# A change to a kernel

A Trainium2 kernel in raw Bass. Each change is traced through the code before it is run; then its result is given, and at the end why.

## The inputs

From the reference program:

~~~python
kernel_name = 'mk_metaformer_d1_conv_nchw384_r4_fc019b'
~~~

The reference program's inputs, by name, type and shape:

~~~text
x: float32 [1, 96, 48, 48]
L0_conv_w_qkv: float32 [288, 96]
L0_conv_b_qkv: float32 [288]
L0_conv_w_dw: float32 [288, 1, 3, 3]
L0_conv_b_dw: float32 [288]
L0_conv_w_proj: float32 [96, 96]
L0_conv_b_proj: float32 [96]
L0_conv_temperature: float32 [8, 1, 1]
L0_conv_a1: float32 [1]
L0_conv_a2: float32 [1]
L0_conv_a3: float32 [1]
L0_conv_a4: float32 [1]
L0_ffn_gate_w: float32 [96, 4]
L0_ffn_gate_b: float32 [4]
L0_ffn_w1: float32 [4, 96, 384]
L0_ffn_b1: float32 [4, 384]
L0_ffn_w2: float32 [4, 384, 96]
L0_ffn_b2: float32 [4, 96]
~~~

## The kernel

This version passes the check below. Parts that the changes do not touch are left out, as marked.

~~~python
import concourse.bass as bass
from concourse import mybir
from contextlib import ExitStack
F32 = mybir.dt.float32
F32R = mybir.dt.float32r
BF16 = mybir.dt.bfloat16
I32 = mybir.dt.int32
ALU = mybir.AluOpType
ACT = mybir.ActivationFunctionType
AX = mybir.AxisListType
C = 96
IMG = 48
TOK = IMG * IMG
POOL = IMG // 2
PIX = POOL * POOL
PAD = POOL + 2
HEADS = 8
DH = C // HEADS
KEEP = (DH // 2, DH * 2 // 3, DH * 3 // 4, DH * 4 // 5)
E = 4
HID = 4 * C
HT = HID // 128
NH = E * HT
CH = 384
NCH = TOK // CH
TPC = CH // 128
NT = TOK // 128
HALF = NCH // 2
NPAIR = NH // 2
LAG = 2
IDLE = (0, 0, 0, 0, 0, 0, 0, 0)
BY_SCALAR = (1, 4)
QKV_BANKS = (0, 1, 2, 3, 6, 7)
TURN_AT = 5
HB = 3
BANK = 512
TB = PIX // C
HP = PIX // 2
P_QKV = 0
P_PROJ = P_QKV + 3 * C
P_GATE = P_PROJ + C
P_DW = P_GATE + E
P_SPLIT = P_DW + 27
P_BDW = P_SPLIT
P_BPROJ = P_BDW + 3
P_TEMP = P_BPROJ + 1
P_A = P_TEMP + 1
P_B2 = P_A + 4
P_END = P_B2 + E
K_ID = 0
K_BLK = K_ID + 128
K_TRI = K_BLK + C
K_TRIE = K_TRI + DH * DH
K_END = K_TRIE + E * E
QKV_ORDER = [(g, c) for half in range(2) for g in (2, 1, 0) for c in range(half * HALF, (half + 1) * HALF)]
def finished(q, first):
    if first:
        return {3: (0, 1), 4: (2,), 5: (3,)}.get(q, ())
    return tuple(e for e in range(E) if (HT * e + HT - 1) // 2 == q)
def build(nc, x, xt, par, b1, w1, w2, const, sel, out):
    ctx = ExitStack()
    with ctx:
        def sb(name, shape, dt=F32):
            return ctx.enter_context(nc.sbuf_tensor(name, shape, dt))
        def sem(name):
            return ctx.enter_context(nc.semaphore(name))
        psum = ctx.enter_context(nc.psum_tensor("psum", [128, 8 * BANK], F32))
        def bank(b, rows=C, cols=BANK, at=0):
            return psum[0:rows, b * BANK + at:b * BANK + at + cols]
        xs = sb("xs", [C, TOK])
        pars = sb("pars", [C + 1, P_END])
# ... lines 72 to 74 left out
        sel_b = sb("sel_b", [128, E * C], BF16)
# ... lines 76 to 87 left out
        xn = sb("xn", [C, TOK])
        xn_hi = sb("xn_hi", [C + 1, TOK], F32R)
        xn_lo = sb("xn_lo", [C + 1, TOK], F32R)
# ... lines 91 to 132 left out
        g8 = sb("g8", [128, NT * 2 * E])
        vprod = sb("vprod", [C, 2 * PIX])
        gs = sb("gs", [128, NT * E])
        gm = sb("gm", [128, NT])
        ge = sb("ge", [128, NT * E])
        gcmp = sb("gcmp", [128, NT * E * E])
        grank = sb("grank", [128, NT * E])
        gate = sb("gate", [128, NT * E])
        gparts = sb("gparts", [128, NT * 3 * E], BF16)
        gateT = sb("gateT", [128, TOK], BF16)
        gb = sb("gb", [C, 2 * CH])
        hf = sb("hf", [128, 2 * 2 * CH])
        h_hi = sb("h_hi", [128, HB * 2 * CH], F32R)
        h_lo = sb("h_lo", [128, HB * 2 * CH], F32R)
        yg = sb("yg", [C, 2 * CH])
        x_in = sem("x_in")
        xt_in = [sem(f"xt_in{i}") for i in range(2)]
        sel_in = sem("sel_in")
        par_in, cst_in, w1_in, w2_in = sem("par_in"), sem("cst_in"), sem("w1_in"), sem("w2_in")
        ones_set = sem("ones_set")
# ... lines 153 to 161 left out
        ln = [{n: sem(f"ln{i}_{n}") for n in
               ("stats", "rstd", "by_vector", "by_scalar", "turned", "hi", "lo")} for i in range(2)]
        x2T_done = sem("x2T_done")
        gate_split = sem("gate_split")
# ... lines 166 to 175 left out
        x2_ready = [sem("x2_ready_vector"), sem("x2_ready_gpsimd")]
        gscore_done, gscore_copied, gsub_done, gexp_done, gparts_done = (
            sem("gscore_done"), sem("gscore_copied"), sem("gsub_done"), sem("gexp_done"), sem("gparts_done"))
        gT_done, gT_copied = sem("gT_done"), sem("gT_copied")
        l1_done, gelu_done, h_split, l2_done = sem("l1_done"), sem("gelu_done"), sem("h_split"), sem("l2_done")
        gb_done, gb_copied, y_gated, acc_done = sem("gb_done"), sem("gb_copied"), sem("y_gated"), sem("acc_done")
        out_done = sem("out_done")
        block = ctx.enter_context(nc.Block())
        def padded(g):
            return pooled[:, g * PAD * PAD:(g + 1) * PAD * PAD].rearrange("p (a b) -> p a b", b=PAD)
        def tap(g, t, r0=0, rows=POOL):
            dy, dx = divmod(t, 3)
            return padded(g)[:, r0 + dy:r0 + dy + rows, dx:dx + POOL]
        def grid(ap):
            return ap.rearrange("p (a b) -> p a b", b=POOL)
        def turn_bank(i, c):
            return c % 2 if i == 1 and c < HALF else 4 + c % 2
        def tap_of(t, ap, b):
            dy, dx = divmod(t, 3)
            r = b * POOL // 2 + dy
            return ap[:, :].rearrange("p (a b) -> p a b", b=PAD)[:, r:r + POOL // 2, dx:dx + POOL]
        def x2_views(b, y):
            xv = xs[:, b * TOK // 2:(b + 1) * TOK // 2].rearrange("p (a y b x) -> p y a b x", y=2, b=POOL, x=2)
            return xv[:, y], grid(pr[:, b * HP:(b + 1) * HP]).unsqueeze(3).broadcast_to([C, POOL // 2, POOL, 2])
        def cols(ap, c, n=CH):
            return ap[:, bass.ds(c * n, n)]
        @block.sync
        def _(sp):
            hw = NT // 2 * C
            sp.dma_start(xT[:, 0:hw], xt[:, 0:hw]).then_inc(xt_in[0], 16)
            sp.dma_start(pars[:, :], par).then_inc(par_in, 16)
            sp.dma_start(w1s[0:C, :].rearrange("p (e h) -> p e h", e=E),
                         w1.rearrange("e d h -> d e h")).then_inc(w1_in, 16)
            sp.dma_start(w1s[C:C + 1, :], b1).then_inc(w1_in, 16)
            sp.dma_start(w2s[:, :].rearrange("p (j d) -> p j d", d=C),
                         w2.rearrange("e (t p) d -> p (e t) d", p=128)).then_inc(w2_in, 16)
            with sp.Fori(0, NCH) as c:
                sp.wait_ge(acc_done, c * E + E)
                sp.dma_start(out[:, bass.ds(c * CH, CH)], cols(xs, c)).then_inc(out_done, 16)
            sp.wait_ge(out_done, 16 * NCH)
        @block.gpsimd
        def _(pool):
            def low(dst, src, hi, done):
                return pool.tensor_tensor(dst, src, hi.bitcast(F32), ALU.subtract).then_inc(done, 1)
            pool.memset(pooled[:, :], 0.0).then_inc(ones_set, 1)
            pool.wait_ge(ones_set, 1)
            pool.memset(xn_hi[C:C + 1, :].bitcast(F32), 1.0).then_inc(lastrow_set, 1)
            pool.memset(xn_lo[C:C + 1, :].bitcast(F32), 0.0).then_inc(lastrow_set, 1)
            pool.wait_ge(lastrow_set, 2)
            pool.wait_ge(par_in, 16)
# ... lines 226 to 229 left out
            def low_diagonal(t):
                w = P_DW + 9 + t
                pool.tensor_scalar(diag_lo[:, t * C:(t + 1) * C], ident[0:C, 0:C],
                                   par_lo[0:C, w:w + 1].bitcast(F32), None, ALU.mult).then_inc(diag_set, 1)
            for t in range(5):
                low_diagonal(t)
            for c in range(NCH):
                pool.wait_ge(ln[0]["hi"], c + 1)
                low(cols(xn_lo, c)[0:C], cols(xn, c), cols(xn_hi, c)[0:C], ln[0]["lo"])
            for t in range(5, 9):
# ... lines 240 to 242 left out
            for t in range(1, 9):
# ... lines 244 to 246 left out
                pool.tensor_tensor(vc[:, :], vc[:, :], vprod[:, (t % 2) * PIX:(t % 2 + 1) * PIX],
                                   ALU.add).then_inc(v_ready, 1)
            pool.wait_ge(w_split, 2)
            low(w1_lo[:, :], w1s[:, :], w1_hi[:, :], w_split)
            pool.wait_ge(w_split, 3)
            low(w2_lo[:, :], w2s[:, :], w2_hi[:, :], w_split)
            pool.wait_ge(w_split, 4)
            pool.wait_ge(gate_split, 1)
            low(gate_r[:, E:2 * E], pars[:, P_GATE:P_GATE + E], gate_r[:, 0:E], gate_split)
            pool.wait_ge(gate_split, 2)
            pool.wait_ge(x_in, 16)
            pool.wait_ge(proj_ready, 2)
            for y in range(2):
                xv, pv = x2_views(1, y)
                pool.tensor_tensor(xv, xv, pv, ALU.add).then_inc(x2_ready[1], 1)
            for c in range(NCH):
                pool.wait_ge(ln[1]["hi"], c + 1)
                low(cols(xn_lo, c)[0:C], cols(xn, c), cols(xn_hi, c)[0:C], ln[1]["lo"])
            pool.wait_ge(ln[1]["lo"], NCH)
            pool.memset(gateT[:, :].bitcast(F32), 0.0).then_inc(ones_set, 1)
            pool.memset(sel_b[:, :].bitcast(F32), 0.0).then_inc(sel_set, 1)
            pool.wait_ge(sel_set, 1)
            pool.wait_ge(ones_set, 2)
            pool.wait_ge(sel_in, 16)
            pool.tensor_copy(sel_b[0:3 * E, :], sels[:, :]).then_inc(sel_set, 1)
            pool.wait_ge(sel_set, 2)
            for c in range(NCH):
                for e in range(E):
                    pool.wait_ge(y_gated, c * E + e + 1)
                    if e:
                        pool.wait_ge(acc_done, c * E + e)
                    pool.tensor_tensor(cols(xs, c), cols(xs, c), cols(yg, e % 2), ALU.add).then_inc(acc_done, 1)
        @block.scalar
        def _(act):
# ... lines 281 to 285 left out
            act.wait_ge(cst_in, 16)
            act.activation(ident_b[:, :], ident, ACT.Copy).then_inc(ident_set, 1)
            act.wait_ge(par_in, 16)
            act.activation(par_hi[:, :], pars[:, 0:P_SPLIT], ACT.Copy).then_inc(par_split, 1)
            act.activation(gate_r[:, 0:E], pars[:, P_GATE:P_GATE + E], ACT.Copy).then_inc(gate_split, 1)
            for t in range(9):
                w = P_DW + 9 + t
                act.activation(diag_hi[:, t * C:(t + 1) * C], ident[0:C, 0:C], ACT.Copy,
                               scale=pars[0:C, w:w + 1]).then_inc(diag_set, 1)
            def normalise(i, c, src):
                act.wait_ge(ln[i]["rstd"], c // HALF + 1)
                for k in range(c * TPC, (c + 1) * TPC):
                    act.activation(xnT[:, k * C:(k + 1) * C], src(k), ACT.Identity, scale=seed[:, k:k + 1],
                                   bias=nmr[:, k:k + 1]).then_inc(ln[i]["by_scalar"], 1)
            def take(i, c):
                act.wait_ge(ln[i]["turned"], c + 1)
                act.activation(cols(xn_hi, c)[0:C], bank(turn_bank(i, c), cols=CH), ACT.Copy)
                act.activation(cols(xn, c), bank(turn_bank(i, c), cols=CH), ACT.Copy).then_inc(ln[i]["hi"], 1)
# ... lines 304 to 311 left out
            def v_product(t):
                w = pars[0:C, P_DW + 18 + t:P_DW + 19 + t]
                if t == 0:
                    act.activation(grid(vc[:, :]), tap(2, t), ACT.Identity, scale=w,
                                   bias=pars[0:C, P_BDW + 2:P_BDW + 3]).then_inc(vprod_done, 1)
                else:
                    if t >= 3:
                        act.wait_ge(v_ready, t - 2)
                    act.activation(grid(vprod[:, (t % 2) * PIX:(t % 2 + 1) * PIX]), tap(2, t), ACT.Copy,
                                   scale=w).then_inc(vprod_done, 1)
# ... lines 322 to 337 left out
            for g in (1, 0):
                for b in range(2):
                    act.wait_ge(qkT_done, 2 * (1 - g) + b + 1)
                    act.activation(qkT[:, g * PIX + b * HP:g * PIX + (b + 1) * HP],
                                   bank(4 + 2 * g + b, cols=HP), ACT.Copy).then_inc(qkT_copied, 1)
            v_product(7)
            v_product(8)
            act.wait_ge(nmax_done, 1)
            act.activation(ex[:, :], sc[:, :], ACT.Exp, bias=nmax[:, 0:1]).then_inc(exp_done, 1)
            for b in range(2):
                act.wait_ge(av_done, b + 1)
                act.activation(go[:, b * HP:(b + 1) * HP], bank(6 + b, cols=HP), ACT.Gelu).then_inc(gelu_o, 1)
            for b in range(2):
                act.wait_ge(proj_done, b + 1)
                act.activation(pr[:, b * HP:(b + 1) * HP], bank(b, cols=HP), ACT.Identity,
                               bias=pars[0:C, P_BPROJ:P_BPROJ + 1]).then_inc(proj_ready, 1)
            x2_tile = lambda k: bank(2 + k // TPC, 128, C, at=k % TPC * C)
            normalise(1, BY_SCALAR[0], x2_tile)
            for c in range(HALF):
                take(1, c)
            normalise(1, BY_SCALAR[1], x2_tile)
            def gates(c, q, first=False):
                for e in finished(q, first):
                    act.wait_ge(gb_done, c * E + e + 1)
                    if not (first and e < 2):
                        act.wait_ge(y_gated, c * E + e - 1)
                    act.activation(cols(gb, e % 2), bank(6 + e % 2, cols=CH), ACT.Copy).then_inc(gb_copied, 1)
            def chunk(c, first=False):
                for p in range(NPAIR):
                    act.wait_ge(l1_done, c * NPAIR + p + 1)
                    if not (first and p < 2):
                        act.wait_ge(h_split, 2 * (c * NPAIR + p - 1))
                    act.activation(cols(hf, p % 2, 2 * CH).rearrange("p (j n) -> p j n", n=CH),
                                   psum[:, (p % 2) * 2 * BANK:(p % 2 + 1) * 2 * BANK]
                                   .rearrange("p (j n) -> p j n", n=BANK)[:, :, 0:CH],
                                   ACT.Gelu).then_inc(gelu_done, 1)
                    if first and p == 0:
                        for d in range(HALF, NCH):
                            take(1, d)
                    if first and p == 2:
                        act.wait_ge(gscore_done, 1)
                        act.activation(g8[:, :], bank(7, 128, NT * 2 * E), ACT.Copy).then_inc(gscore_copied, 1)
                    if first and p == 3:
                        act.wait_ge(gsub_done, 1)
                        act.activation(ge[:, :], gs[:, :], ACT.Exp).then_inc(gexp_done, 1)
                    if first and p == 4:
                        act.wait_ge(ones_set, 2)
                        for b in range(3):
                            act.wait_ge(gT_done, b + 1)
                            act.activation(gateT[0:3 * E, b * 768:(b + 1) * 768],
                                           psum[0:3 * E, (6 + b % 2) * BANK:(6 + b % 2) * BANK + 384].bitcast(BF16),
                                           ACT.Copy).then_inc(gT_copied, 1)
                    if p >= LAG:
                        gates(c, p - LAG, first)
                    elif not first:
                        gates(c - 1, p - LAG + NPAIR)
            chunk(0, True)
            with act.Fori(1, NCH) as c:
                chunk(c)
            for q in range(NPAIR - LAG, NPAIR):
                gates(NCH - 1, q)
        @block.vector
        def _(dve):
            chain = [0]
            def link(ins, meanwhile=None):
                chain[0] += 1
                ins.then_inc(dve_chain, 1)
                if meanwhile:
                    meanwhile()
                dve.wait_ge(dve_chain, chain[0])
# ... lines 408 to 420 left out
            def ln_vector(i, eps, src, ready):
                done = ln[i]["stats"]
                moments = mv[:, :].rearrange("p (t k) -> p t k", k=2)
                halves = [range(h * NT // 2, (h + 1) * NT // 2) for h in range(2)]
                by_vector = [[k for k in tiles if k // TPC not in BY_SCALAR] for tiles in halves]
                def statistics(k):
                    ready(k)
                    dve.bn_stats(stats[:, k * 6:(k + 1) * 6], src(k)).then_inc(done, 1)
                def normalise(k):
                    dve.tensor_scalar(xnT[:, k * C:(k + 1) * C], src(k), mv[:, 2 * k:2 * k + 1],
                                      seed[:, k:k + 1], ALU.subtract, ALU.mult).then_inc(ln[i]["by_vector"], 1)
                for k in halves[0]:
                    statistics(k)
                for half, tiles in enumerate(halves):
                    z = slice(tiles[0], tiles[-1] + 1)
                    for k in tiles:
                        dve.wait_ge(done, k + 1)
                        ins = dve.bn_aggr(mv[:, 2 * k:2 * k + 2], stats[:, k * 6:(k + 1) * 6])
                    waiting = [(statistics, k) for k in halves[1]] if half == 0 else \
                        [(normalise, k) for k in by_vector[0]]
                    steps = iter(waiting)
                    def meanwhile():
                        for work, k in steps:
                            work(k)
                            break
                    link(ins, meanwhile)
                    link(dve.tensor_scalar(var[:, z], moments[:, z, 1], eps, None, ALU.add))
                    link(rsqrt(seed[:, z], var[:, z], nhalf[:, z], newton[:, z], newton2[:, z], meanwhile))
                    dve.scalar_tensor_tensor(nmr[:, z], moments[:, z, 0], -1.0, seed[:, z], ALU.mult,
                                             ALU.mult).then_inc(ln[i]["rstd"], 1)
                for k in by_vector[1]:
                    normalise(k)
            def x_arrives(k):
                if k % (NT // 2) == 0:
                    dve.wait_ge(xt_in[k // (NT // 2)], 16)
# ... lines 456 to 505 left out
            dve.tensor_tensor(att_blk[:, :].rearrange("p (h d) -> p h d", d=DH),
                              att[:, :].unsqueeze(1).broadcast_to([C, HEADS, DH]),
                              cst[0:C, K_BLK:K_BLK + C].rearrange("p (h d) -> p h d", d=DH),
                              ALU.mult).then_inc(att_ready, 1)
            dve.wait_ge(attT_done, 1)
            dve.tensor_copy(attT[:, :], bank(4, cols=C)).then_inc(attT_copied, 1)
            dve.wait_ge(x_in, 16)
            dve.wait_ge(proj_ready, 1)
            for y in range(2):
                xv, pv = x2_views(0, y)
                dve.tensor_tensor(xv, xv, pv, ALU.add).then_inc(x2_ready[0], 1)
            def x2_arrives(k):
                if k % TPC == 0:
                    dve.wait_ge(x2T_done, k // TPC + 1)
            ln_vector(1, 1e-5, lambda k: bank(2 + k // TPC, 128, C, at=k % TPC * C), x2_arrives)
            g3 = lambda t: t[:, :].rearrange("p (t e) -> p t e", e=E)
            per_e = lambda t: t[:, :].unsqueeze(2).broadcast_to([128, NT, E])
            g8v = g8[:, :].rearrange("p (t k e) -> p t k e", k=2, e=E)
            def score_steps():
                dve.wait_ge(gscore_copied, 1)
                link(dve.tensor_tensor(g3(gs), g8v[:, :, 0], g8v[:, :, 1], ALU.add))
                link(dve.tensor_reduce(gm[:, :], g3(gs), AX.X, ALU.max))
                dve.tensor_tensor(g3(gs), g3(gs), per_e(gm), ALU.subtract).then_inc(gsub_done, 1)
            def gate_steps():
                dve.wait_ge(gexp_done, 1)
                link(dve.tensor_reduce(gm[:, :], g3(ge), AX.X, ALU.add))
                link(dve.reciprocal(gm[:, :], gm[:, :]))
                link(dve.tensor_tensor(g3(gs), g3(ge), per_e(gm), ALU.mult))
                g4 = lambda t: t[:, :].rearrange("p (t i j) -> p t i j", i=E, j=E)
                gother = g3(gs).unsqueeze(2).broadcast_to([128, NT, E, E])
                gown = g3(gs).unsqueeze(3).broadcast_to([128, NT, E, E])
                link(dve.tensor_tensor(g4(gcmp), gother, gown, ALU.is_gt))
                for i in range(1, E):
                    ins = dve.tensor_tensor(g4(gcmp)[:, :, i, 0:i], gother[:, :, i, 0:i], gown[:, :, i, 0:i],
                                            ALU.is_ge)
                link(ins)
                link(dve.tensor_reduce(grank[:, :], g4(gcmp), AX.X, ALU.add))
                link(dve.scalar_tensor_tensor(gate[:, :], grank[:, :], 2.0, gs[:, :], ALU.is_lt, ALU.mult))
                link(dve.tensor_reduce(gm[:, :], g3(gate), AX.X, ALU.add))
                link(dve.tensor_scalar(gm[:, :], gm[:, :], 1e-9, None, ALU.add))
                link(dve.reciprocal(gm[:, :], gm[:, :]))
                link(dve.tensor_tensor(g3(gate), g3(gate), per_e(gm), ALU.mult))
                part = gparts[:, :].rearrange("p (t k e) -> p t k e", k=3, e=E)
                link(dve.tensor_copy(part[:, :, 0], g3(gate)))
                link(dve.tensor_tensor(g3(gs), g3(gate), part[:, :, 0], ALU.subtract))
                link(dve.tensor_copy(part[:, :, 1], g3(gs)))
                dve.tensor_tensor(part[:, :, 2], g3(gs), part[:, :, 1], ALU.subtract).then_inc(gparts_done, 1)
            def outputs(c, q, first=False):
                for e in finished(q, first):
                    dve.wait_ge(l2_done, c * NH + (e + 1) * HT)
                    dve.wait_ge(gb_copied, c * E + e + 1)
                    if not (first and e < 2):
                        dve.wait_ge(acc_done, c * E + e - 1)
                    dve.scalar_tensor_tensor(cols(yg, e % 2), bank(4 + e % 2, cols=CH),
                                             pars[0:C, P_B2 + e:P_B2 + e + 1], cols(gb, e % 2),
                                             ALU.add, ALU.mult).then_inc(y_gated, 1)
            def chunk(c, first=False):
                for p in range(NPAIR):
                    n = c * NPAIR + p
                    dve.wait_ge(gelu_done, n + 1)
                    if not (first and p < HB):
                        dve.wait_ge(l2_done, 2 * (n - HB + 1))
                    h = cols(hf, p % 2, 2 * CH)
                    hi, lo = cols(h_hi, p % HB, 2 * CH), cols(h_lo, p % HB, 2 * CH)
                    dve.tensor_copy(hi, h).then_inc(h_split, 1)
                    dve.wait_ge(h_split, 2 * n + 1)
                    dve.tensor_tensor(lo, h, hi.bitcast(F32), ALU.subtract).then_inc(h_split, 1)
                    if first and p == 2:
                        score_steps()
                    if first and p == 3:
                        gate_steps()
                    if p >= LAG:
                        outputs(c, p - LAG, first)
                    elif not first:
                        outputs(c - 1, p - LAG + NPAIR)
            chunk(0, True)
            with dve.Fori(1, NCH) as c:
                chunk(c)
            for q in range(NPAIR - LAG, NPAIR):
                outputs(NCH - 1, q)
        @block.tensor
        def _(pe):
            def idle(n, b):
                for _ in range(n):
                    pe.matmul(bank(b, 128), idle_b[:, 0:128], idle_b[:, :], start=True, stop=True)
            def turn_back(i, c):
                if c >= 2:
                    pe.wait_ge(ln[i]["hi"], c - 1)
                which = "by_scalar" if c in BY_SCALAR else "by_vector"
                before = sum((d in BY_SCALAR) == (c in BY_SCALAR) for d in range(c)) * TPC
                if i == 1 and c == HALF:
                    pe.wait_ge(ln[i][which], before + TPC)
                for t in range(TPC):
                    k = c * TPC + t
                    pe.wait_ge(ln[i][which], before + t + 1)
                    ins = pe.transpose(bank(turn_bank(i, c), cols=128, at=t * 128), xnT[:, k * C:(k + 1) * C], ident)
                ins.then_inc(ln[i]["turned"], 1)
            def three(o, w_hi, w_lo, m_hi, m_lo, start=True, stop=True):
                pe.matmul(o, w_hi, m_hi, start=start, stop=False)
                pe.matmul(o, w_lo, m_hi, start=False, stop=False)
                return pe.matmul(o, w_hi, m_lo, start=False, stop=stop)
# ... lines 607 to 640 left out
            def turn(g, b):
                for t in range(TB // 2):
                    at = g * PIX + b * HP + t * C
                    ins = pe.transpose(bank(4 + 2 * g + b, cols=C, at=t * C), qkc[:, at:at + C], ident[0:C, 0:C])
                ins.then_inc(qkT_done, 1)
# ... lines 646 to 668 left out
            for b in range(2):
                pe.matmul(bank(6 + b, cols=HP), attT[:, :], vc[:, b * HP:(b + 1) * HP],
                          start=True, stop=True).then_inc(av_done, 1)
            for b in range(2):
                pe.wait_ge(gelu_o, b + 1)
                pe.matmul(bank(b, cols=HP), pars[0:C, P_PROJ:P_PROJ + C], go[:, b * HP:(b + 1) * HP],
                          start=True, stop=True).then_inc(proj_done, 1)
            idle(IDLE[5], 2)
            for c in range(NCH):
                pe.wait_ge(x2_ready[c // HALF], 2)
                for t in range(TPC):
                    k = c * TPC + t
                    ins = pe.transpose(bank(2 + c, 128, C, at=t * C), xs[:, k * 128:(k + 1) * 128], ident[0:C, 0:C])
                ins.then_inc(x2T_done, 1)
            idle(IDLE[6], 0)
            for c in range(HALF):
                turn_back(1, c)
            def gate_scores():
                pe.wait_ge(ln[1]["lo"], NCH)
                pe.wait_ge(gate_split, 2)
                for k in range(NT):
                    w = slice(k * 128, (k + 1) * 128)
                    pe.matmul(bank(7, 128, 2 * E, at=k * 2 * E), xn_hi[:, w], gate_r[:, :], start=True, stop=False,
                              skip_group_check=True)
                    ins = pe.matmul(bank(7, 128, E, at=k * 2 * E), xn_lo[:, w], gate_r[:, 0:E], start=False,
                                    stop=True, skip_group_check=True)
                ins.then_inc(gscore_done, 1)
            def turn_gates():
                pe.wait_ge(gparts_done, 1)
                pe.wait_ge(sel_set, 2)
                for b in range(3):
                    if b == 2:
                        pe.wait_ge(gT_copied, 1)
                    dst = psum[0:3 * E, (6 + b % 2) * BANK:(6 + b % 2) * BANK + 384].bitcast(BF16)
                    for t in range(6):
                        k = b * 6 + t
                        ins = pe.transpose(dst[:, t * 128:(t + 1) * 128],
                                           gparts[:, k * 3 * E:(k + 1) * 3 * E], ident_b[:, :])
                    ins.then_inc(gT_done, 1)
            pe.wait_ge(ln[1]["hi"], HALF)
            pe.wait_ge(ln[1]["lo"], 1)
            pe.wait_ge(w_split, 4)
            def first_product(c, p):
                for j in (2 * p, 2 * p + 1):
                    w = slice(j * 128, (j + 1) * 128)
                    ins = three(bank(2 * (p % 2) + j % 2, 128, CH), w1_hi[:, w], w1_lo[:, w], cols(xn_hi, c),
                                cols(xn_lo, c))
                ins.then_inc(l1_done, 1)
            def second_product(c, q, first=False):
                for e in finished(q, first):
                    if not (first and e < 2):
                        pe.wait_ge(gb_copied, c * E + e - 1)
                    pe.matmul(bank(6 + e % 2, cols=CH), sel_b[:, e * C:(e + 1) * C], cols(gateT, c),
                              start=True, stop=True).then_inc(gb_done, 1)
                pe.wait_ge(h_split, 2 * (c * NPAIR + q + 1))
                for j in (2 * q, 2 * q + 1):
                    e, t = divmod(j, HT)
                    if t == 0 and not (first and e < 2):
                        pe.wait_ge(y_gated, c * E + e - 1)
                    o = bank(4 + e % 2, cols=CH)
                    w = slice(j * C, (j + 1) * C)
                    at = (q % HB) * 2 * CH + (j % 2) * CH
                    ins = three(o, w2_hi[:, w], w2_lo[:, w], h_hi[:, at:at + CH], h_lo[:, at:at + CH],
                                start=(t == 0), stop=(t == HT - 1))
                    ins.then_inc(l2_done, 1)
            def chunk(c, first=False):
                for p in range(NPAIR):
                    if not (first and p < 2):
                        pe.wait_ge(gelu_done, c * NPAIR + p - 1)
                    first_product(c, p)
                    if first and p == 1:
                        for d in range(HALF, NCH):
                            turn_back(1, d)
                        pe.wait_ge(ln[1]["hi"], NCH)
                    if p >= LAG:
                        second_product(c, p - LAG, first)
                    elif not first:
                        second_product(c - 1, p - LAG + NPAIR)
                    if first and p == 2:
                        gate_scores()
                    if first and p == 4:
                        turn_gates()
                        pe.wait_ge(gT_copied, 3)
            chunk(0, True)
            with pe.Fori(1, NCH) as c:
                chunk(c)
            for q in range(NPAIR - LAG, NPAIR):
                second_product(NCH - 1, q)
def _constants():
    import numpy as np
    k = np.zeros((128, K_END), np.float32)
    k[:, K_ID:K_ID + 128] = np.eye(128)
    k[:C, K_BLK:K_BLK + C] = np.kron(np.eye(HEADS), np.ones((DH, DH)))
    k[:, K_TRI:K_TRI + DH * DH] = np.tril(np.ones((DH, DH)), -1).reshape(-1)
    k[:, K_TRIE:K_TRIE + E * E] = np.tril(np.ones((E, E)), -1).reshape(-1)
    return k
def kernel(x, L0_conv_w_qkv, L0_conv_b_qkv, L0_conv_w_dw, L0_conv_b_dw, L0_conv_w_proj, L0_conv_b_proj,
# ... lines 766 to 785 left out
    arrays = {
# ... lines 787 to 793 left out
        "sel": np.tile(np.repeat(np.eye(E, dtype=np.float32), C, axis=1), (3, 1)),
    }
    nc = bacc.Bacc("TRN2", target_bir_lowering=False, num_devices=1)
    args = [nc.dram_tensor(n, a.shape, mb.dt.float32, kind="ExternalInput").ap() for n, a in arrays.items()]
    out = nc.dram_tensor("out", (C, TOK), mb.dt.float32, kind="ExternalOutput").ap()
# ... lines 799 to 802 left out
~~~

## The check

Each version is built for the chip and then run in the instruction-level simulator with its race detector on. The run must end, and the outputs must be finite and agree with the reference within bounds. A version can fail by a data race, a semaphore race, a deadlock, NaN or inf, wrong values, a read of memory that it has not written, or a refusal by the build. The simulator fills memory that was never written with NaN and refuses most reads of bytes that still belong to an earlier tile.

## Change 1, to the kernel above

~~~diff
--- before.py
+++ after.py
@@ -53,10 +53,19 @@
 K_TRIE = K_TRI + DH * DH
 K_END = K_TRIE + E * E
 QKV_ORDER = [(g, c) for half in range(2) for g in (2, 1, 0) for c in range(half * HALF, (half + 1) * HALF)]
-def finished(q, first):
-    if first:
-        return {3: (0, 1), 4: (2,), 5: (3,)}.get(q, ())
+def finished(q):
     return tuple(e for e in range(E) if (HT * e + HT - 1) // 2 == q)
+def gated_now(c, p):
+    late = {1: (0, 1), 2: (2, 3)} if is_chunk(c, 1) else {}
+    if p >= LAG and not is_chunk(c, 0):
+        now = [(c, e) for e in finished(p - LAG)]
+    elif p < LAG and not is_chunk(c, 0) and not is_chunk(c, 1):
+        now = [(c - 1, e) for e in finished(p - LAG + NPAIR)]
+    else:
+        now = []
+    return [(0, e) for e in late.get(p, ())] + now
+def is_chunk(c, n):
+    return isinstance(c, int) and c == n
 def build(nc, x, xt, par, b1, w1, w2, const, sel, out):
     ctx = ExitStack()
     with ctx:
@@ -135,6 +144,7 @@
         gs = sb("gs", [128, NT * E])
         gm = sb("gm", [128, NT])
         ge = sb("ge", [128, NT * E])
+        ginv = sb("ginv", [128, NT])
         gcmp = sb("gcmp", [128, NT * E * E])
         grank = sb("grank", [128, NT * E])
         gate = sb("gate", [128, NT * E])
@@ -144,6 +154,7 @@
         hf = sb("hf", [128, 2 * 2 * CH])
         h_hi = sb("h_hi", [128, HB * 2 * CH], F32R)
         h_lo = sb("h_lo", [128, HB * 2 * CH], F32R)
+        y0 = sb("y0", [C, E * CH])
         yg = sb("yg", [C, 2 * CH])
         x_in = sem("x_in")
         xt_in = [sem(f"xt_in{i}") for i in range(2)]
@@ -179,6 +190,10 @@
         gT_done, gT_copied = sem("gT_done"), sem("gT_copied")
         l1_done, gelu_done, h_split, l2_done = sem("l1_done"), sem("gelu_done"), sem("h_split"), sem("l2_done")
         gb_done, gb_copied, y_gated, acc_done = sem("gb_done"), sem("gb_copied"), sem("y_gated"), sem("acc_done")
+        y0_done = sem("y0_done")
+        gchain = sem("gate_chain")
+        gscore_summed, gmax_done, gprob_done, ginv_done = (
+            sem("gscore_summed"), sem("gmax_done"), sem("gprob_done"), sem("ginv_done"))
         out_done = sem("out_done")
         block = ctx.enter_context(nc.Block())
         def padded(g):
@@ -186,6 +201,10 @@
         def tap(g, t, r0=0, rows=POOL):
             dy, dx = divmod(t, 3)
             return padded(g)[:, r0 + dy:r0 + dy + rows, dx:dx + POOL]
+        def by_tile(t):
+            return t[:, :].rearrange("p (t e) -> p t e", e=E)
+        def per_expert(t):
+            return t[:, :].unsqueeze(2).broadcast_to([128, NT, E])
         def grid(ap):
             return ap.rearrange("p (a b) -> p a b", b=POOL)
         def turn_bank(i, c):
@@ -217,6 +236,25 @@
         def _(pool):
             def low(dst, src, hi, done):
                 return pool.tensor_tensor(dst, src, hi.bitcast(F32), ALU.subtract).then_inc(done, 1)
+            def gate_steps():
+                pool.wait_ge(gscore_copied, 1)
+                g8v = g8[:, :].rearrange("p (t k e) -> p t k e", k=2, e=E)
+                pool.tensor_tensor(by_tile(gs), g8v[:, :, 0], g8v[:, :, 1], ALU.add).then_inc(gscore_summed, 1)
+                pool.wait_ge(gmax_done, 1)
+                pool.tensor_tensor(by_tile(gs), by_tile(gs), per_expert(gm), ALU.subtract).then_inc(gsub_done, 1)
+                pool.wait_ge(ginv_done, 1)
+                pool.tensor_tensor(by_tile(gs), by_tile(ge), per_expert(ginv), ALU.mult).then_inc(gprob_done, 1)
+                pool.wait_ge(ginv_done, 2)
+                pool.tensor_tensor(by_tile(gate), by_tile(gate), per_expert(ginv), ALU.mult).then_inc(gchain, 1)
+                part = gparts[:, :].rearrange("p (t k e) -> p t k e", k=3, e=E)
+                pool.wait_ge(gchain, 1)
+                pool.tensor_copy(part[:, :, 0], by_tile(gate)).then_inc(gchain, 1)
+                pool.wait_ge(gchain, 2)
+                pool.tensor_tensor(by_tile(gs), by_tile(gate), part[:, :, 0], ALU.subtract).then_inc(gchain, 1)
+                pool.wait_ge(gchain, 3)
+                pool.tensor_copy(part[:, :, 1], by_tile(gs)).then_inc(gchain, 1)
+                pool.wait_ge(gchain, 4)
+                pool.tensor_tensor(part[:, :, 2], by_tile(gs), part[:, :, 1], ALU.subtract).then_inc(gparts_done, 1)
             pool.memset(pooled[:, :], 0.0).then_inc(ones_set, 1)
             pool.wait_ge(ones_set, 1)
             pool.memset(xn_hi[C:C + 1, :].bitcast(F32), 1.0).then_inc(lastrow_set, 1)
@@ -259,10 +297,7 @@
             for y in range(2):
                 xv, pv = x2_views(1, y)
                 pool.tensor_tensor(xv, xv, pv, ALU.add).then_inc(x2_ready[1], 1)
-            for c in range(NCH):
-                pool.wait_ge(ln[1]["hi"], c + 1)
-                low(cols(xn_lo, c)[0:C], cols(xn, c), cols(xn_hi, c)[0:C], ln[1]["lo"])
-            pool.wait_ge(ln[1]["lo"], NCH)
+            pool.wait_ge(x2_ready[1], 2)
             pool.memset(gateT[:, :].bitcast(F32), 0.0).then_inc(ones_set, 1)
             pool.memset(sel_b[:, :].bitcast(F32), 0.0).then_inc(sel_set, 1)
             pool.wait_ge(sel_set, 1)
@@ -270,6 +305,11 @@
             pool.wait_ge(sel_in, 16)
             pool.tensor_copy(sel_b[0:3 * E, :], sels[:, :]).then_inc(sel_set, 1)
             pool.wait_ge(sel_set, 2)
+            for c in range(NCH):
+                pool.wait_ge(ln[1]["hi"], c + 1)
+                low(cols(xn_lo, c)[0:C], cols(xn, c), cols(xn_hi, c)[0:C], ln[1]["lo"])
+            pool.wait_ge(ln[1]["lo"], NCH)
+            gate_steps()
             for c in range(NCH):
                 for e in range(E):
                     pool.wait_ge(y_gated, c * E + e + 1)
@@ -356,46 +396,58 @@
             for c in range(HALF):
                 take(1, c)
             normalise(1, BY_SCALAR[1], x2_tile)
-            def gates(c, q, first=False):
-                for e in finished(q, first):
-                    act.wait_ge(gb_done, c * E + e + 1)
-                    if not (first and e < 2):
-                        act.wait_ge(y_gated, c * E + e - 1)
-                    act.activation(cols(gb, e % 2), bank(6 + e % 2, cols=CH), ACT.Copy).then_inc(gb_copied, 1)
-            def chunk(c, first=False):
+            def gates(c, e):
+                act.wait_ge(gb_done, c * E + e + 1)
+                if not (is_chunk(c, 0) and e < 2):
+                    act.wait_ge(y_gated, c * E + e - 1)
+                act.activation(cols(gb, e % 2), bank(6 + e % 2, cols=CH), ACT.Copy).then_inc(gb_copied, 1)
+            def keep_outputs(q):
+                for e in finished(q):
+                    act.wait_ge(l2_done, (e + 1) * HT)
+                    act.activation(cols(y0, e), bank(4 + e % 2, cols=CH), ACT.Identity,
+                                   bias=pars[0:C, P_B2 + e:P_B2 + e + 1]).then_inc(y0_done, 1)
+            def chunk(c):
                 for p in range(NPAIR):
                     act.wait_ge(l1_done, c * NPAIR + p + 1)
-                    if not (first and p < 2):
+                    if not (is_chunk(c, 0) and p < 2):
                         act.wait_ge(h_split, 2 * (c * NPAIR + p - 1))
                     act.activation(cols(hf, p % 2, 2 * CH).rearrange("p (j n) -> p j n", n=CH),
                                    psum[:, (p % 2) * 2 * BANK:(p % 2 + 1) * 2 * BANK]
                                    .rearrange("p (j n) -> p j n", n=BANK)[:, :, 0:CH],
                                    ACT.Gelu).then_inc(gelu_done, 1)
-                    if first and p == 0:
-                        for d in range(HALF, NCH):
-                            take(1, d)
-                    if first and p == 2:
-                        act.wait_ge(gscore_done, 1)
-                        act.activation(g8[:, :], bank(7, 128, NT * 2 * E), ACT.Copy).then_inc(gscore_copied, 1)
-                    if first and p == 3:
-                        act.wait_ge(gsub_done, 1)
-                        act.activation(ge[:, :], gs[:, :], ACT.Exp).then_inc(gexp_done, 1)
-                    if first and p == 4:
-                        act.wait_ge(ones_set, 2)
-                        for b in range(3):
-                            act.wait_ge(gT_done, b + 1)
-                            act.activation(gateT[0:3 * E, b * 768:(b + 1) * 768],
-                                           psum[0:3 * E, (6 + b % 2) * BANK:(6 + b % 2) * BANK + 384].bitcast(BF16),
-                                           ACT.Copy).then_inc(gT_copied, 1)
-                    if p >= LAG:
-                        gates(c, p - LAG, first)
-                    elif not first:
-                        gates(c - 1, p - LAG + NPAIR)
-            chunk(0, True)
-            with act.Fori(1, NCH) as c:
+                    if is_chunk(c, 0):
+                        if p == 0:
+                            take(1, HALF)
+                            take(1, HALF + 1)
+                        if p == 1:
+                            take(1, HALF + 2)
+                        if p == 4:
+                            act.wait_ge(gscore_done, 1)
+                            act.activation(g8[:, :], bank(7, 128, NT * 2 * E), ACT.Copy).then_inc(gscore_copied, 1)
+                        if p == 5:
+                            act.wait_ge(gsub_done, 1)
+                            act.activation(ge[:, :], gs[:, :], ACT.Exp).then_inc(gexp_done, 1)
+                        if p >= LAG:
+                            keep_outputs(p - LAG)
+                    if is_chunk(c, 1):
+                        if p < LAG:
+                            keep_outputs(p - LAG + NPAIR)
+                        if p == 0:
+                            act.wait_ge(ones_set, 2)
+                            for b in range(3):
+                                act.wait_ge(gT_done, b + 1)
+                                act.activation(gateT[0:3 * E, b * 768:(b + 1) * 768],
+                                               psum[0:3 * E, (6 + b % 2) * BANK:(6 + b % 2) * BANK + 384]
+                                               .bitcast(BF16), ACT.Copy).then_inc(gT_copied, 1)
+                    for d, e in gated_now(c, p):
+                        gates(d, e)
+            chunk(0)
+            chunk(1)
+            with act.Fori(2, NCH) as c:
                 chunk(c)
             for q in range(NPAIR - LAG, NPAIR):
-                gates(NCH - 1, q)
+                for e in finished(q):
+                    gates(NCH - 1, e)
         @block.vector
         def _(dve):
             chain = [0]
@@ -518,71 +570,60 @@
                 if k % TPC == 0:
                     dve.wait_ge(x2T_done, k // TPC + 1)
             ln_vector(1, 1e-5, lambda k: bank(2 + k // TPC, 128, C, at=k % TPC * C), x2_arrives)
-            g3 = lambda t: t[:, :].rearrange("p (t e) -> p t e", e=E)
-            per_e = lambda t: t[:, :].unsqueeze(2).broadcast_to([128, NT, E])
-            g8v = g8[:, :].rearrange("p (t k e) -> p t k e", k=2, e=E)
-            def score_steps():
-                dve.wait_ge(gscore_copied, 1)
-                link(dve.tensor_tensor(g3(gs), g8v[:, :, 0], g8v[:, :, 1], ALU.add))
-                link(dve.tensor_reduce(gm[:, :], g3(gs), AX.X, ALU.max))
-                dve.tensor_tensor(g3(gs), g3(gs), per_e(gm), ALU.subtract).then_inc(gsub_done, 1)
-            def gate_steps():
-                dve.wait_ge(gexp_done, 1)
-                link(dve.tensor_reduce(gm[:, :], g3(ge), AX.X, ALU.add))
-                link(dve.reciprocal(gm[:, :], gm[:, :]))
-                link(dve.tensor_tensor(g3(gs), g3(ge), per_e(gm), ALU.mult))
-                g4 = lambda t: t[:, :].rearrange("p (t i j) -> p t i j", i=E, j=E)
-                gother = g3(gs).unsqueeze(2).broadcast_to([128, NT, E, E])
-                gown = g3(gs).unsqueeze(3).broadcast_to([128, NT, E, E])
-                link(dve.tensor_tensor(g4(gcmp), gother, gown, ALU.is_gt))
+            def choose_experts():
+                dve.wait_ge(gprob_done, 1)
+                g4 = gcmp[:, :].rearrange("p (t i j) -> p t i j", i=E, j=E)
+                other = by_tile(gs).unsqueeze(2).broadcast_to([128, NT, E, E])
+                own = by_tile(gs).unsqueeze(3).broadcast_to([128, NT, E, E])
+                link(dve.tensor_tensor(g4, other, own, ALU.is_gt))
                 for i in range(1, E):
-                    ins = dve.tensor_tensor(g4(gcmp)[:, :, i, 0:i], gother[:, :, i, 0:i], gown[:, :, i, 0:i],
-                                            ALU.is_ge)
+                    ins = dve.tensor_tensor(g4[:, :, i, 0:i], other[:, :, i, 0:i], own[:, :, i, 0:i], ALU.is_ge)
                 link(ins)
-                link(dve.tensor_reduce(grank[:, :], g4(gcmp), AX.X, ALU.add))
+                link(dve.tensor_reduce(grank[:, :], g4, AX.X, ALU.add))
                 link(dve.scalar_tensor_tensor(gate[:, :], grank[:, :], 2.0, gs[:, :], ALU.is_lt, ALU.mult))
-                link(dve.tensor_reduce(gm[:, :], g3(gate), AX.X, ALU.add))
+                link(dve.tensor_reduce(gm[:, :], by_tile(gate), AX.X, ALU.add))
                 link(dve.tensor_scalar(gm[:, :], gm[:, :], 1e-9, None, ALU.add))
-                link(dve.reciprocal(gm[:, :], gm[:, :]))
-                link(dve.tensor_tensor(g3(gate), g3(gate), per_e(gm), ALU.mult))
-                part = gparts[:, :].rearrange("p (t k e) -> p t k e", k=3, e=E)
-                link(dve.tensor_copy(part[:, :, 0], g3(gate)))
-                link(dve.tensor_tensor(g3(gs), g3(gate), part[:, :, 0], ALU.subtract))
-                link(dve.tensor_copy(part[:, :, 1], g3(gs)))
-                dve.tensor_tensor(part[:, :, 2], g3(gs), part[:, :, 1], ALU.subtract).then_inc(gparts_done, 1)
-            def outputs(c, q, first=False):
-                for e in finished(q, first):
+                dve.reciprocal(ginv[:, :], gm[:, :]).then_inc(ginv_done, 1)
+            def output(c, e):
+                dve.wait_ge(gb_copied, c * E + e + 1)
+                if not (is_chunk(c, 0) and e < 2):
+                    dve.wait_ge(acc_done, c * E + e - 1)
+                if is_chunk(c, 0):
+                    dve.wait_ge(y0_done, e + 1)
+                    dve.tensor_tensor(cols(yg, e % 2), cols(y0, e), cols(gb, e % 2), ALU.mult).then_inc(y_gated, 1)
+                else:
                     dve.wait_ge(l2_done, c * NH + (e + 1) * HT)
-                    dve.wait_ge(gb_copied, c * E + e + 1)
-                    if not (first and e < 2):
-                        dve.wait_ge(acc_done, c * E + e - 1)
                     dve.scalar_tensor_tensor(cols(yg, e % 2), bank(4 + e % 2, cols=CH),
                                              pars[0:C, P_B2 + e:P_B2 + e + 1], cols(gb, e % 2),
                                              ALU.add, ALU.mult).then_inc(y_gated, 1)
-            def chunk(c, first=False):
+            def chunk(c):
                 for p in range(NPAIR):
                     n = c * NPAIR + p
                     dve.wait_ge(gelu_done, n + 1)
-                    if not (first and p < HB):
+                    if not (is_chunk(c, 0) and p < HB):
                         dve.wait_ge(l2_done, 2 * (n - HB + 1))
                     h = cols(hf, p % 2, 2 * CH)
                     hi, lo = cols(h_hi, p % HB, 2 * CH), cols(h_lo, p % HB, 2 * CH)
                     dve.tensor_copy(hi, h).then_inc(h_split, 1)
                     dve.wait_ge(h_split, 2 * n + 1)
                     dve.tensor_tensor(lo, h, hi.bitcast(F32), ALU.subtract).then_inc(h_split, 1)
-                    if first and p == 2:
-                        score_steps()
-                    if first and p == 3:
-                        gate_steps()
-                    if p >= LAG:
-                        outputs(c, p - LAG, first)
-                    elif not first:
-                        outputs(c - 1, p - LAG + NPAIR)
-            chunk(0, True)
-            with dve.Fori(1, NCH) as c:
+                    if is_chunk(c, 0) and p == 4:
+                        dve.wait_ge(gscore_summed, 1)
+                        dve.tensor_reduce(gm[:, :], by_tile(gs), AX.X, ALU.max).then_inc(gmax_done, 1)
+                    if is_chunk(c, 0) and p == 5:
+                        dve.wait_ge(gexp_done, 1)
+                        link(dve.tensor_reduce(gm[:, :], by_tile(ge), AX.X, ALU.add))
+                        dve.reciprocal(ginv[:, :], gm[:, :]).then_inc(ginv_done, 1)
+                        choose_experts()
+                    for d, e in gated_now(c, p):
+                        output(d, e)
+            chunk(0)
+            chunk(1)
+            with dve.Fori(2, NCH) as c:
                 chunk(c)
             for q in range(NPAIR - LAG, NPAIR):
-                outputs(NCH - 1, q)
+                for e in finished(q):
+                    output(NCH - 1, e)
         @block.tensor
         def _(pe):
             def idle(n, b):
@@ -683,16 +724,16 @@
             idle(IDLE[6], 0)
             for c in range(HALF):
                 turn_back(1, c)
-            def gate_scores():
-                pe.wait_ge(ln[1]["lo"], NCH)
-                pe.wait_ge(gate_split, 2)
-                for k in range(NT):
+            def gate_scores(tiles):
+                for k in tiles:
+                    pe.wait_ge(ln[1]["lo"], k // TPC + 1)
                     w = slice(k * 128, (k + 1) * 128)
                     pe.matmul(bank(7, 128, 2 * E, at=k * 2 * E), xn_hi[:, w], gate_r[:, :], start=True, stop=False,
                               skip_group_check=True)
                     ins = pe.matmul(bank(7, 128, E, at=k * 2 * E), xn_lo[:, w], gate_r[:, 0:E], start=False,
                                     stop=True, skip_group_check=True)
-                ins.then_inc(gscore_done, 1)
+                if k == NT - 1:
+                    ins.then_inc(gscore_done, 1)
             def turn_gates():
                 pe.wait_ge(gparts_done, 1)
                 pe.wait_ge(sel_set, 2)
@@ -714,45 +755,65 @@
                     ins = three(bank(2 * (p % 2) + j % 2, 128, CH), w1_hi[:, w], w1_lo[:, w], cols(xn_hi, c),
                                 cols(xn_lo, c))
                 ins.then_inc(l1_done, 1)
-            def second_product(c, q, first=False):
-                for e in finished(q, first):
-                    if not (first and e < 2):
-                        pe.wait_ge(gb_copied, c * E + e - 1)
-                    pe.matmul(bank(6 + e % 2, cols=CH), sel_b[:, e * C:(e + 1) * C], cols(gateT, c),
-                              start=True, stop=True).then_inc(gb_done, 1)
+            def spread(c, e):
+                if not (is_chunk(c, 0) and e < 2):
+                    pe.wait_ge(gb_copied, c * E + e - 1)
+                pe.matmul(bank(6 + e % 2, cols=CH), sel_b[:, e * C:(e + 1) * C], cols(gateT, c),
+                          start=True, stop=True).then_inc(gb_done, 1)
+            def output_bank_free(c, e):
+                if is_chunk(c, 0):
+                    if e >= 2:
+                        pe.wait_ge(y0_done, e - 1)
+                elif is_chunk(c, 1) and e < 2:
+                    pe.wait_ge(y0_done, E + e - 1)
+                else:
+                    pe.wait_ge(y_gated, c * E + e - 1)
+            def second_product(c, q):
                 pe.wait_ge(h_split, 2 * (c * NPAIR + q + 1))
                 for j in (2 * q, 2 * q + 1):
                     e, t = divmod(j, HT)
-                    if t == 0 and not (first and e < 2):
-                        pe.wait_ge(y_gated, c * E + e - 1)
+                    if t == 0:
+                        output_bank_free(c, e)
                     o = bank(4 + e % 2, cols=CH)
                     w = slice(j * C, (j + 1) * C)
                     at = (q % HB) * 2 * CH + (j % 2) * CH
                     ins = three(o, w2_hi[:, w], w2_lo[:, w], h_hi[:, at:at + CH], h_lo[:, at:at + CH],
                                 start=(t == 0), stop=(t == HT - 1))
                     ins.then_inc(l2_done, 1)
-            def chunk(c, first=False):
+            def chunk(c):
                 for p in range(NPAIR):
-                    if not (first and p < 2):
+                    if not (is_chunk(c, 0) and p < 2):
                         pe.wait_ge(gelu_done, c * NPAIR + p - 1)
+                    for d, e in gated_now(c, p):
+                        spread(d, e)
                     first_product(c, p)
-                    if first and p == 1:
-                        for d in range(HALF, NCH):
-                            turn_back(1, d)
-                        pe.wait_ge(ln[1]["hi"], NCH)
+                    if is_chunk(c, 0):
+                        if p == 0:
+                            turn_back(1, HALF)
+                            turn_back(1, HALF + 1)
+                        if p == 1:
+                            turn_back(1, HALF + 2)
+                            pe.wait_ge(gate_split, 2)
+                            gate_scores(range(0, NT // 2))
+                        if p == LAG:
+                            pe.wait_ge(ln[1]["hi"], NCH)
+                        if p == 3:
+                            gate_scores(range(NT // 2, NT * 3 // 4))
                     if p >= LAG:
-                        second_product(c, p - LAG, first)
-                    elif not first:
+                        second_product(c, p - LAG)
+                    elif not is_chunk(c, 0):
                         second_product(c - 1, p - LAG + NPAIR)
-                    if first and p == 2:
-                        gate_scores()
-                    if first and p == 4:
+                    if is_chunk(c, 0) and p == 3:
+                        gate_scores(range(NT * 3 // 4, NT))
+                    if is_chunk(c, 1) and p == 0:
                         turn_gates()
-                        pe.wait_ge(gT_copied, 3)
-            chunk(0, True)
-            with pe.Fori(1, NCH) as c:
+            chunk(0)
+            chunk(1)
+            with pe.Fori(2, NCH) as c:
                 chunk(c)
             for q in range(NPAIR - LAG, NPAIR):
+                for e in finished(q):
+                    spread(NCH - 1, e)
                 second_product(NCH - 1, q)
 def _constants():
     import numpy as np
~~~

### Trace

1. Diff inventory, in order.
 - `finished` loses its first-chunk map; `gated_now` and `is_chunk` are new.
 - New SBUF `ginv` (72 B per partition) and `y0` (4·384·4 = 6144 B). New semaphores `y0_done`, `gchain`, `gscore_summed`, `gmax_done`, `gprob_done`, `ginv_done`.
 - `by_tile` and `per_expert` helpers.
 - Pool: new `gate_steps` on `gs`, `gate`, `gparts`; memsets of `gateT` and `sel_b` move ahead of the second `low` loop.
 - Scalar: `gates(c, e)`, `keep_outputs` (banks 4/5 into `y0`), takes of chunks 3–5 split, the g8 copy moved to p=4, Exp to p=5, the gateT copies to chunk 1 p=0; Fori starts at 2.
 - Vector: softmax pieces move to Pool; `output(c, e)` reads `y0` for chunk 0.
 - Tensor: `gate_scores(tiles)` in three parts (bank 7), `spread` (banks 6/7) moved before `first_product`, `output_bank_free`, turn-backs split, `turn_gates` moved to chunk 1 p=0, `pe.wait_ge(gT_copied, 3)` removed.

2. Index arithmetic. HT=3, NH=12, NPAIR=6. `finished`: q=1 gives e0, 2 gives e1, 4 gives e2, 5 gives e3. `gated_now`: chunk 0 gives nothing; chunk 1 p=1 gives (0,0),(0,1); p=2 gives (0,2),(0,3); p=3 gives (1,0); p=4 gives (1,1). In the loop, p=0 gives (c-1,2), p=1 (c-1,3), p=3 (c,0), p=4 (c,1). Each (c,e) occurs once in order, and the tail gives (5,2),(5,3). A Fori register is not an int, so `is_chunk` is false there, which suits c≥2.

3. Turn-backs and banks 4/5. PE p=0 runs `turn_back(1,3)` into bank 5 (hi≥2) and `turn_back(1,4)` into bank 4 (hi≥3). ACT has taken 0–2 before chunk 0. `turn_back(1,5)` at p=1 needs hi≥4, which ACT gives at p=0 in `take(1, HALF)`. Is bank 4 written by `second_product(0,0)` before chunk 4 is taken? `if p == LAG: pe.wait_ge(ln[1]["hi"], NCH)` stands before it, so no.

4. Bank 7 and early scores. Bank 7 holds x2 tiles of chunk 5 until they are normalised. `turn_back(1,5)` waits by_vector up to 12, which covers all three of those tiles, before `gate_scores(range(0, NT // 2))`. Each start clears bits for the whole bank, but its accumulating partner follows at once, so no open group loses its bits. Waits on lo of 1..3, then up to 5, then 6 are met by Pool, which waits hi only. `gscore_done` fires with k=17 alone.

5. Pool gate chain. g8 copy at ACT p=4 waits `gscore_done`, issued in PE p=3. Then Pool sum, DVE max (`gmax_done`), Pool subtract, ACT Exp, DVE sum and `ginv` 1, Pool product (`gprob_done`), DVE choice, `ginv_done` 2, Pool parts. Could gm be overwritten while Pool reads it? The second write of gm waits `gexp_done`, which follows `gsub_done`. Could the second `ginv` write overtake Pool's first read? It follows the `gprob_done` wait. The rewrite of `gs` follows `ginv_done` 2, after DVE's linked reads. Pool-to-Pool steps wait on `gchain`. All operands are SBUF, legal for that engine.

6. y0 and accumulator banks. `keep_outputs` raises `y0_done` to 1 at chunk 0 p=3 (l2≥3), 2 at p=4 (l2≥6), 3 at chunk 1 p=0 (l2≥9), 4 at p=1 (l2≥12). PE needs 1 for e2 (second_product(0,3)), 2 for e3 (second_product(0,4)), 3 and 4 for chunk 1 e0, e1. Afterwards e2 of chunk 1 waits y_gated≥5, its bank's reader (1,0), reached on DVE at p=3. y0 is read after `y0_done >= e + 1`. Nothing cycles here.

7. Deadlock at the chunk boundary. ACT chunk 1 p=0 needs l1≥7, h_split≥10, l2≥9, then gT_done 1..3. PE gives `first_product(1,0)`, `second_product(0,4)`, then `turn_gates`, which waits `gparts_done`. DVE reaches `choose_experts` in chunk 0 p=5 with l2≥6. `b == 2` waits gT_copied≥1, which ACT gives after gT_done 1. It proceeds.

8. The removed wait. In the older text `turn_gates()` was followed by `pe.wait_ge(gT_copied, 3)`. Now the call ends PE's chunk 1 p=0 and nothing stands after it. Transposes use bank 6 for b=0, bank 7 for b=1, bank 6 again for b=2. ACT reads each with `act.wait_ge(gT_done, b + 1)` and an activation out of bank 6+b%2.
 PE's next instructions, chunk 1 p=1: `pe.wait_ge(gelu_done, c * NPAIR + p - 1)` = 6. Then `spread(0,0)`: `if not (is_chunk(c, 0) and e < 2)` is false, so no `gb_copied` wait, and a matmul writes bank 6, columns 0..383 of rows 0..95. `spread(0,1)` then writes bank 7 likewise.
 Does something else order these after the copies? gelu_done 6 is the last Gelu of chunk 0, before ACT's gT copies in its program; Gelu 7 also precedes them. The only copy count PE has seen is gT_copied≥1, so copy b=0 is finished. Copies b=1 (bank 7) and b=2 (bank 6) are not waited for.
 The copy of b=2 cannot start until gT_done 3, the last transpose. The matmul into bank 6 is next on PE with its gelu wait already met. Both touch bank 6, rows 0..11, the same bytes: PE write against ACT read, unordered. The Trainium skill says such a pair of engines on one bank and quadrant collides, and that engines order only through semaphores. This is a failure.

9. Does the data read by the spread stay valid? Chunk 0 reads gateT columns 0..383, in copy b=0 (0..767), which is ordered by gT_copied≥1. So the fault is the WAR on banks 6 and 7, first. Chunk 1's spreads wait gb_copied≥3 or more, and ACT's `gates` come after all gT copies in program, so later columns are ordered.

10. Remaining places. Pool's earlier memset of gateT precedes ACT's copies through `ones_set` 2; sel_b is covered by `sel_set` 2 before the spreads. Six more semaphores fit. The SBUF growth is about 6 KiB; left-out allocations prevent a total, and the printed buffers sum to well under half the space.

11. Weighing. Chunk 0 and the gate chain close on their waits, and no cycle appears. The spread of chunk 0 into banks 6 and 7 has lost its wait on `gT_copied` 3 and is unordered with ACT's copies b=1 and b=2 on every schedule. Overwritten gate values would follow from it, but the race is met first. The forecast is a data race.

Verdict before the run: it fails with a data race (chance of passing: 4 in 100).

### Result

The version failed with a data race.

~~~text
PsumBankConflict: PSUM bank conflict (core 0): PE WRITE(psum) and the earlier Activation READ(psum) both use PSUM bank 7, partitions 0-31, and nothing orders them: the earlier instruction is Activation instruction #91 and engine PE is only synchronized with Activation instructions through #90.
Prior Instruction I-404 : ACT Activation wait:S[gT_done]>=2 out=[dt.bfloat16@gateT_set+768:[[2304, 12], [1, 768]]] in=[dt.bfloat16@psum_set+7168:[[8192, 12], [1, 768]], 0, 1, 0] func=ActivationFunctionType.Copy  update:S[gT_copied]++1
Current Instruction I-1589 :  PE Matmult out=[dt.float32@psum_set+3584:[[4096, 96], [1, 384]]] in=[dt.bfloat16@gateT_set:[[2304, 128], [1, 384]], dt.bfloat16@sel_b_set+96:[[384, 128], [1, 96]]] start_tensor_calc=True stop_tensor_calc=True tile_size=(128, 128) tile_position=(0, 0)  update:S[gb_done]++1
~~~

## Trying a fix

Step 8 found this fault: PE's `Matmult` of `spread(0, 1)` writes bank 7 while Activation #91, the `gateT` copy that waits `gT_done` >= 2, may still read it; PE knows Activation through #90. The repair restores `gT_copied` >= 3 after `turn_gates()`, which also covers bank 6.

~~~diff
--- before.py
+++ after.py
@@ -808,4 +808,5 @@
                     if is_chunk(c, 1) and p == 0:
                         turn_gates()
+                        pe.wait_ge(gT_copied, 3)
             chunk(0)
             chunk(1)
~~~

All three copies then end before either spread writes bank 6 or 7. The new risk is a cycle, but before its copies ACT needs only `l1_done` 7, `h_split` 10, `l2_done` 9 and the transposes, all issued by PE or DVE ahead of this wait. A later race hidden by the first remains possible in the new chunk 1 or in left-out lines; the printed waits on `y0_done`, `y_gated` and `gb_copied` appear closed. Chance of passing: 90 in 100.

The patched version passed the check.

The pass confirms the order of the copies before the spreads; no chip ran the patched version. It cures the fault without extra order: only PE's `gelu_done` wait, already met, stands between the new wait and `spread(0, 0)`. Any overlap lost there is one the copies forbid. The forecast's "ACT needs only" omits `act.wait_ge(ones_set, 2)`, which Pool had met before `gate_steps()`, so the argument against a cycle holds.

## Why change 1 failed

The rule is that two engines may not access one PSUM bank and quadrant unordered; it stands in the message and on the Trainium skill's PSUM page. Before the change, `turn_gates()` and its wait ran in chunk 0 at p=4, and the first gate matmuls followed at p=5, so their guard needed no wait. By that page an overlap on a chip raises `PSUM_COLLISION` and mostly corrupts the reader's data, so harm is possible there (not run).

The trace in hindsight. Step 8 decided it: "The only copy count PE has seen is gT_copied≥1". It works out the bank 6 pair, copy b=2 against `spread(0,0)`, while the message names bank 7, copy b=1 against `spread(0,1)`; both lack the same wait, and step 9 names both banks. Step 10 left the SBUF total open because of left-out allocations; the run got past the build, which settles it. The patched version keeps the gate chain and `y0` paths of steps 5 to 7 and passes, so the doubts closed there stay closed. The trace named no second fault, and the run showed none.

To carry over. When code that uses PSUM is moved, list the waits that stood directly after it and check that each later access to those banks and quadrants is still ordered, directly or through other waits, after the earlier accesses by another engine, especially where a first-trip guard skips the usual wait.
